# A change to a kernel

A Trainium2 kernel in Tile. Each change is traced through the code before it is run; then its result is given, and at the end why.

## The inputs

From the reference program:

~~~python
kernel_name = 'mk_hybrid_d2_jaxref_r8_632e92'
~~~

The reference program's inputs, by name, type and shape:

~~~text
L0_attn_a_X: float32 [2, 1024, 256]
L0_attn_a_Wq: float32 [256, 512]
L0_attn_a_Wk: float32 [256, 256]
L0_attn_a_Wv: float32 [256, 256]
L0_attn_a_Wo: float32 [512, 256]
L0_attn_b_Wq: float32 [256, 256]
L0_attn_b_Wk: float32 [256, 64]
L0_attn_b_Wv: float32 [256, 64]
L0_attn_b_Wproj: float32 [256, 256]
L0_ffn_W1: float32 [512, 256]
L0_ffn_b1: float32 [512]
L0_ffn_W2: float32 [512, 512]
L0_ffn_b2: float32 [512]
L0_ffn_W3: float32 [256, 512]
L0_ffn_b3: float32 [256]
L1_attn_a_Wq: float32 [256, 512]
L1_attn_a_Wk: float32 [256, 128]
L1_attn_a_Wv: float32 [256, 64]
L1_attn_a_Wo: float32 [256, 256]
L1_attn_a_lq1: float32 [16, 16]
L1_attn_a_lq2: float32 [16, 16]
L1_attn_a_lk1: float32 [16, 16]
L1_attn_a_lk2: float32 [16, 16]
L1_attn_a_rms_w: float32 [16]
L1_attn_b_Wq: float32 [256, 256]
L1_attn_b_Wk: float32 [256, 256]
L1_attn_b_Wv: float32 [256, 256]
L1_attn_b_Wo: float32 [256, 256]
L1_attn_b_Wbeta: float32 [256, 16]
L1_attn_b_ln_w: float32 [16, 16]
L1_attn_b_ln_b: float32 [16, 16]
L1_attn_b_Wg1: float32 [256, 16]
L1_attn_b_Wg2: float32 [16, 256]
L1_attn_b_norm_w: float32 [256]
L1_ffn_gate_W_packed: int32 [2048, 128]
L1_ffn_gate_scales: float32 [2048, 8]
L1_ffn_up_W_packed: int32 [2048, 128]
L1_ffn_up_scales: float32 [2048, 8]
L1_ffn_down_W_packed: int32 [256, 1024]
L1_ffn_down_scales: float32 [256, 64]
~~~

## The kernel

This version passes the check below. Parts that the changes do not touch are left out, as marked.

~~~python
import math
from contextlib import ExitStack
import numpy as np
import concourse.bass as bass
import concourse.tile as tile
from concourse import mybir
from concourse.masks import make_identity
F32 = mybir.dt.float32
I32 = mybir.dt.int32
BF16 = mybir.dt.bfloat16
AF = mybir.ActivationFunctionType
ALU = mybir.AluOpType
# ... lines 13 to 15 left out
B, T, C = 2, 1024, 256
NT = B * T
P = 128
NTT = NT // P
NB = T // P
# ... lines 21 to 30 left out
class Net:
    def __init__(self, ctx, tc, ins):
        self.tc, self.nc, self.ins = tc, tc.nc, ins
        self._flip = 0
        self.const = ctx.enter_context(tc.tile_pool(name="const", bufs=1))
# ... lines 36 to 42 left out
    def make_constants(self):
        nc, const = self.nc, self.const
        self.ident = const.tile([P, P], F32, name="ident")
        make_identity(nc, self.ident)
# ... lines 47 to 61 left out
        nc.vector.tensor_copy(self.ident_h, self.ident)
        nc.vector.tensor_copy(self.neg_h, self.neg)
        nc.vector.tensor_scalar(
            self.negT_h, self.tri, 1.0, -NEG, ALU.subtract, ALU.mult
# ... lines 66 to 77 left out
        at = 0
# ... lines 79 to 89 left out
    def load_rope(self, pool, name, d):
        t = pool.tile([P, 2, NB, d], F32, name=name)
        self.nc.scalar.dma_start(t, self.ins[name])
        return t[:, 0], t[:, 1]
    def copy(self, out, in_, scale=None):
        self._flip ^= 1
        if self._flip:
            if scale is None:
                self.nc.scalar.copy(out, in_)
            else:
                self.nc.scalar.activation(out, in_, AF.Copy, scale=scale)
        elif scale is None:
            self.nc.vector.tensor_copy(out, in_)
        else:
            self.nc.vector.tensor_scalar_mul(out, in_, scale)
    def layernorm_T(self, pool, work, psum, by_parity=False):
        nc = self.nc
        xT = pool.tile([P, 2, NT], F32, name="xnT")
        for b in range(B):
            st = work.tile([P, NB, 6], F32, tag="ln_st", name="ln_st")
            mv = work.tile([P, NB, 2], F32, tag="ln_mv", name="ln_mv")
            rstd = work.tile([P, NB], F32, tag="ln_rstd", name="ln_rstd")
            for i in range(NB):
                nc.vector.bn_stats(st[:, i, :], self.x[:, b * NB + i, :])
                nc.vector.bn_aggr(mv[:, i, :], st[:, i, :])
            nc.scalar.activation(rstd, mv[:, :, 1], AF.Sqrt, bias=self.eps[1e-5])
            nc.vector.reciprocal(rstd, rstd)
            for i in range(0, NB, 2):
                pt = psum.tile([P, 2, 2 * P], F32, tag="ln_t", name="ln_t")
                for j in range(2):
                    xn = work.tile([P, C], F32, tag="ln_xn", name="ln_xn")
                    nc.vector.tensor_scalar(
                        xn, self.x[:, b * NB + i + j, :], mv[:, i + j, 0:1],
                        rstd[:, i + j : i + j + 1], ALU.subtract, ALU.mult,
                    )
                    for kc in range(2):
                        src = xn[:, kc::2] if by_parity else xn[:, kc * P : (kc + 1) * P]
                        nc.tensor.transpose(pt[:, kc, j * P : (j + 1) * P], src, self.ident)
                t0 = (b * NB + i) * P
                self.copy(xT[:, :, t0 : t0 + 2 * P], pt)
        return xT
    def rsqrt(self, work, x, scale, add, tag):
        nc = self.nc
        y, z, w, n = (
            work.tile(list(x.shape), F32, tag=f"{tag}_{k}", name=f"rsq_{k}") for k in "yzwn"
        )
        k = (1024.0 / 27.0) ** 2
        nc.vector.tensor_scalar(n, x, k * scale, k * add, ALU.mult, ALU.add)
        nc.vector.tensor_scalar(
            y.bitcast(I32), n.bitcast(I32), -0.5, 1597463007.0, ALU.mult, ALU.add
        )
        nc.vector.tensor_tensor(z, y, y, ALU.mult)
        nc.vector.tensor_tensor(w, z, n, ALU.mult)
        nc.vector.scalar_tensor_tensor(z, w, -10.0 / 3.0, w, ALU.add, ALU.mult)
        nc.vector.scalar_tensor_tensor(y, z, 5.0, y, ALU.add, ALU.mult)
        nc.vector.tensor_tensor(z, y, y, ALU.mult)
# ... lines 146 to 164 stand in the diff
        nc = self.nc
        for b in range(B):
            for kc in range(2):
                src = xn[:, b, kc::2] if by_parity else xn[:, b, kc * P : (kc + 1) * P]
                nc.tensor.transpose(pt[:, kc, b * P : (b + 1) * P], src, self.ident)
        xT = work.tile([P, 2, B * P], F32, tag="xT", name="xT")
        nc.scalar.activation(xT, pt, AF.Copy, scale=-1.0)
        return xT
    def project(self, out, xT, tt, w, lo, hi):
        n = w.shape[1]
        for kc in range(n):
            self.nc.tensor.matmul(
                out, xT[:, kc, tt * P : (tt + 1) * P], w[:, kc, lo:hi],
                start=(kc == 0), stop=(kc == n - 1),
            )
    def add_projected(self, psum, work, y, i, tt, wo, bufs, bufs_t):
        nc = self.nc
        n = wo.shape[1]
        pt = psum.tile([P, 4, P], F32, tag="tp", name="yt_ps", bufs=bufs_t)
        for j in range(n):
            nc.tensor.transpose(pt[:, j, :], y[:, i, j * P : (j + 1) * P], self.ident)
        yT = work.tile([P, n, P], F32, tag="yT", name="yT")
        self.copy(yT, pt[:, 0:n, :])
        po = psum.tile([P, C], F32, tag="proj", name="po", bufs=bufs)
        for j in range(n):
            nc.tensor.matmul(po, yT[:, j, :], wo[:, j, :], start=(j == 0), stop=(j == n - 1))
        nc.vector.tensor_tensor(self.x[:, tt, :], self.x[:, tt, :], po, ALU.add)
    def rope(self, work, src, heads, d, cos, sin, halves, adds, tag):
        nc = self.nc
        t1 = work.tile([P, heads, d], F32, tag=f"{tag}1", name="rope1", bufs=1)
        t2 = work.tile([P, heads, d], F32, tag=f"{tag}2", name="rope2", bufs=1)
        s3 = src.rearrange("p (h d) -> p h d", d=d)
        nc.vector.tensor_tensor(
            t1, s3, cos.unsqueeze(1).to_broadcast([P, heads, d]), ALU.mult
        )
        for j in range(2):
            if halves:
                here = slice(j * d // 2, (j + 1) * d // 2)
                there = slice((1 - j) * d // 2, (2 - j) * d // 2)
            else:
                here, there = slice(j, d, 2), slice(1 - j, d, 2)
            nc.vector.tensor_tensor(
                t2[:, :, here], s3[:, :, there],
                sin[:, here].unsqueeze(1).to_broadcast([P, heads, d // 2]), ALU.mult,
# ... lines 209 to 211 left out
    def attn_a(self, w, wo, cos, sin):
        nc, tc = self.nc, self.tc
        with ExitStack() as ctx:
            big = ctx.enter_context(tc.tile_pool(name="a_big", bufs=1))
            work = ctx.enter_context(tc.tile_pool(name="a_work", bufs=2))
            with tc.tile_pool(name="a_ps_ln", bufs=2, space=PSUM) as ps:
                xT = self.layernorm_T(big, work, ps)
            ps = ctx.enter_context(tc.tile_pool(name="a_ps", bufs=1, space=PSUM))
# ... lines 220 to 224 left out
            for b in range(B):
                kT = big.tile([P, 2, T], F32, tag="kT", name="kT", bufs=2)
                v = big.tile([P, NB, 8, 32], F32, tag="v", name="v", bufs=2)
                for c in range(2):
                    inputs, next_rounds, next_outs = self.attn_a_chunk(pools, b, c, kT, v)
# ... lines 230 to 232 left out
    def attn_a_chunk(self, pools, b, c, kT, v):
        nc = self.nc
        ps, big, work, xT, w, wo, cos, sin, ones = pools
        NH, NKV, HD = 16, 8, 32
        qT = big.tile([P, 2, 2, 512], F32, tag="qT", name="qT", bufs=2)
        yT = big.tile([P, 4, 512], F32, tag="yT", name="yT", bufs=2)
        roped = {}
        def psum(name):
            return ps.tile([P, 2, 512], F32, tag="sc", name=name, bufs=3)
        def project(j):
            i = 4 * c + j
            pp = psum("pp")
            pq, pkv = pp[:, 0, :], pp[:, 1, :]
            self.project(pq, xT, b * NB + i, w, 0, 512)
            self.project(pkv, xT, b * NB + i, w, 512, 1024)
            qr = work.tile([P, 2, 2, 4, HD], F32, tag="qr", name="qr")
            kr = work.tile([P, NKV, HD], F32, tag="kr", name="kr")
            self.rope(work, pq, NH, HD, cos[:, i, :], sin[:, i, :], True,
                      [(qr[:, u].rearrange("p r s d -> p s r d"),
                        lambda t, u=u: t[:, 8 * u : 8 * u + 8, :].rearrange(
                            "p (s r) d -> p s r d", r=2)) for u in range(2)], "rq")
            self.rope(work, pkv[:, 0:256], NKV, HD, cos[:, i, :], sin[:, i, :], True,
                      [(kr, lambda t: t)], "rq")
            nc.scalar.copy(v[:, i], pkv[:, 256:512].rearrange("p (h d) -> p h d", d=HD))
            roped[j] = qr, kr
        def transpose(j):
            i = 4 * c + j
            qr, kr = roped[j]
            pt = psum("t_ps").rearrange("p a (n q) -> p (a n) q", q=P)
            for n in range(4):
                nc.tensor.transpose(pt[:, n, :], qr[:, n // 2, n % 2], self.ident)
            for u in range(2):
                nc.tensor.transpose(pt[:, 4 + u, :], kr[:, 4 * u : 4 * u + 4, :], self.ident)
            nc.scalar.copy(
                qT.rearrange("p u r t -> p (u r) t")[:, :, j * P : (j + 1) * P], pt[:, 0:4]
            )
            nc.vector.tensor_copy(kT[:, :, i * P : (i + 1) * P], pt[:, 4:6, :])
# ... lines 270 to 272 left out
        def scores(n):
            u, r, kb = order[n]
            q0 = max(512 * c, kb * P)
            m, off = 512 * (c + 1) - q0, q0 - 512 * c
            pr = work.tile([P, 4, 512], F32, tag="pr", name="pr", bufs=3)
            tiles = [psum("s") for _ in range(2)]
            for s in range(4):
                rows = slice(32 * s, 32 * s + 32)
                nc.tensor.matmul(
                    tiles[s // 2][:, s % 2, 0:m], kT[rows, u, kb * P : (kb + 1) * P],
                    qT[rows, u, r, off:512], start=True, stop=True,
                )
            for h in range(2):
                th = work.tile([P, 2, 512], F32, tag="th", name="th")
                nc.scalar.activation(
                    th[:, :, 0:m], tiles[h][:, :, 0:m], AF.Tanh, scale=1.0 / (16.0 * 50.0)
                )
                nc.scalar.activation(
                    pr[:, 2 * h : 2 * h + 2, off:512], th[:, :, 0:m], AF.Exp, scale=50.0
                )
                if kb >= 4 * c:
                    d = pr[:, 2 * h : 2 * h + 2, off : off + P]
                    nc.gpsimd.tensor_tensor(
                        d, d, self.tri.unsqueeze(1).to_broadcast([P, 2, P]), ALU.mult
                    )
            probs[n] = pr, off
        def weigh(n):
            u, r, kb = order[n]
            pr, off = probs.pop(n)
            if kb == 0:
                acc[0] = [ps.tile([P, 512], F32, tag=t, name=t) for t in ("py", "sm")]
            py, sm = acc[0]
            for out, s_of in ((py, True), (sm, False)):
# ... lines 306 to 311 left out
            if kb == end:
                turned = [work.tile([P, 16, 32], F32, tag=f"tn{k}", name="turned", bufs=1) for k in "ys"]
                for t, a in zip(turned, (py, sm)):
# ... lines 315 to 323 left out
        def both(n):
            if n < len(order):
                scores(n)
            if n > 0:
                weigh(n - 1)
        def output(j):
            po = psum("po")[:, 0, 0:C]
# ... lines 331 to 334 left out
            xs = self.x[:, b * NB + 4 * c + j, :]
# ... lines 336 to 343 left out
        return (
            inputs, [step(both, n) for n in range(len(order) + 1)],
            [step(output, j) for j in range(4)],
        )
    def ffn0(self, w1, w2, w3, b1, b2, b3):
        nc, tc = self.nc, self.tc
        with ExitStack() as ctx:
            big = ctx.enter_context(tc.tile_pool(name="f_big", bufs=1))
            work = ctx.enter_context(tc.tile_pool(name="f_work", bufs=2))
            ps = ctx.enter_context(tc.tile_pool(name="f_ps", bufs=2, space=PSUM))
            xT = self.layernorm_T(big, work, ps)
            for c in range(4):
                cols = slice(c * 512, (c + 1) * 512)
                h1 = work.tile([P, 4, 512], F32, tag="h1", name="h1")
                h2 = work.tile([P, 4, 512], F32, tag="h2", name="h2")
                for src, at, n, w, bias, dst in (
                    (xT, cols, 2, w1, b1, h1), (h1, slice(0, 512), 4, w2, b2, h2),
# ... lines 361 to 380 left out
    def attn_b(self, w, wo, cos, sin):
        nc, tc = self.nc, self.tc
        with ExitStack() as ctx:
            big = ctx.enter_context(tc.tile_pool(name="b_big", bufs=1))
            work = ctx.enter_context(tc.tile_pool(name="b_work", bufs=2))
            with tc.tile_pool(name="b_ps_ln", bufs=2, space=PSUM) as ps:
                xT = self.layernorm_T(big, work, ps)
            ps = ctx.enter_context(tc.tile_pool(name="b_ps", bufs=1, space=PSUM))
# ... lines 389 to 397 left out
            for b in range(B):
                kT = big.tile([P, T], F32, tag="kT", name="kT", bufs=2)
                v = big.tile([P, NB, 4, 32], F32, tag="v", name="v", bufs=2)
                nc.gpsimd.memset(v[:, :, :, 16:32], 1.0)
                for c in range(2):
                    first, next_second, next_outs = self.attn_b_chunk(
                        pools, b, c, kT, v, qpad[c]
# ... lines 405 to 408 left out
    def attn_b_chunk(self, pools, b, c, kT, v, qk):
        nc = self.nc
        ps, big, work, xT, w, wo, cos, sin, kpad = pools
        HD = 16
        qT = big.tile([P, 4, 512], F32, tag="qT", name="qT")
        qmT = big.tile([P, 4, 512], F32, tag="qmT", name="qmT", bufs=2)
        yT = big.tile([P, 2, 512], F32, tag="yT", name="yT", bufs=2)
        nm2 = work.tile([P, 4, 4, 4], F32, tag="nm2", name="nm2")
        def psum(name):
            return ps.tile([P, 512], F32, tag="sc", name=name, bufs=6)
        def project(j):
            i = 4 * c + j
            pp = psum("pp")
            self.project(pp[:, 0:384], xT, b * NB + i, w, 0, 384)
# ... lines 423 to 425 left out
            self.rope(
# ... lines 427 to 431 left out
                ], "rq",
# ... lines 433 to 436 left out
        def transposed(j, dst):
            pt = psum("qt_ps").rearrange("p (t q) -> p t q", q=P)
            for t in range(4):
                nc.tensor.transpose(pt[:, t, :], qk[:, j, t], self.ident)
            self.copy(dst[:, :, j * P : (j + 1) * P], pt)
        def transpose(j):
            i = 4 * c + j
            pt = psum("kt_ps")[:, 0:P]
            nc.tensor.transpose(pt, kpad[i % 2], self.ident)
            nc.scalar.copy(kT[:, i * P : (i + 1) * P], pt)
            transposed(j, qT)
        def highest(j, t, lo):
            i = 4 * c + j
            n = min(512, (i + 1) * P - lo)
            diag = lo + n == (i + 1) * P
            tiles = [psum("s1") for _ in range(4)]
            for g in range(4):
                rows = slice(32 * g, 32 * g + 32)
                nc.tensor.matmul(
                    tiles[g][:, 0:n], qT[rows, t, j * P : (j + 1) * P], kT[rows, lo : lo + n],
                    start=True, stop=not diag,
                )
            for g in range(4):
                if diag:
                    nc.tensor.matmul(
                        tiles[g][:, n - P : n], self.ident_h, self.neg_h, start=False, stop=True
                    )
                out = qk[:, j, t, g, HD : HD + 1] if lo == 0 else nm2[:, j, t, g : g + 1]
                nc.vector.tensor_reduce(out, tiles[g][:, 0:n], AX.X, ALU.max, negate=True)
        def maxima(j):
            if c == 1:
                m = qk[:, j, :, :, HD]
                nc.vector.tensor_tensor(m, m, nm2[:, j], ALU.min)
# ... lines 470 to 473 left out
        def scores(n):
            t, kb = order[n]
            q0 = max(512 * c, kb * P)
            m, off = 512 * (c + 1) - q0, q0 - 512 * c
            pr = work.tile([P, 4, 512], F32, tag="pr", name="pr", bufs=3)
            tiles = [psum("s2") for _ in range(4)]
            diag = kb >= 4 * c
            for g in range(4):
                rows = slice(32 * g, 32 * g + 32)
                nc.tensor.matmul(
                    tiles[g][:, 0:m], kT[rows, kb * P : (kb + 1) * P], qmT[rows, t, off:512],
                    start=True, stop=not diag,
                )
            for g in range(4):
                if diag:
                    nc.tensor.matmul(
                        tiles[g][:, 0:P], self.ident_h, self.negT_h, start=False, stop=True
                    )
                nc.scalar.activation(pr[:, g, off:512], tiles[g][:, 0:m], AF.Exp, scale=0.25)
            probs[n] = pr, off
# ... lines 494 to 497 left out
                acc[0] = ps.tile([P, 512], F32, tag="py", name="py", bufs=2)
# ... lines 499 to 506 left out
        def both(n):
            if n < len(order):
                scores(n)
            if n > 0:
                weigh(n - 1)
        def output(j):
            po = psum("po")[:, 0:C]
# ... lines 514 to 517 left out
            xs = self.x[:, b * NB + 4 * c + j, :]
# ... lines 519 to 522 left out
        for j in range(4):
# ... lines 524 to 526 left out
            quads = [
                step(highest, j, t, lo)
                for lo in range(0, (4 * c + j + 1) * P, 512) for t in range(4)
# ... lines 530 to 535 left out
        return (
            first, [step(both, n) for n in range(len(order) + 1)],
# ... lines 538 to 547 left out
        at = 16 * (t % 2)
# ... lines 549 to 556 left out
    def diff_lambda(self, ins):
        nc = self.nc
        nl = self.const.tile([P, 16], F32, name="neg_lam")
        with self.tc.tile_pool(name="lam", bufs=1) as pool:
# ... lines 561 to 570 left out
            nc.vector.tensor_tensor(nl, e[:, 1, :], e[:, 0, :], ALU.subtract)
            nc.vector.tensor_scalar_add(nl, nl, -(0.8 - 0.6 * math.exp(0.0)))
        return nl
    def attn_d_ffn1(self, w, wo, cos, sin, nlam, rms_w, deq):
        nc, tc = self.nc, self.tc
        NH, NKV, D = 16, 4, 16
        with ExitStack() as ctx:
            big = ctx.enter_context(tc.tile_pool(name="d_big", bufs=1))
            work = ctx.enter_context(tc.tile_pool(name="d_work", bufs=2))
            ps = ctx.enter_context(tc.tile_pool(name="d_ps", bufs=1, space=PSUM))
            nc.vector.tensor_scalar(
                wo, wo, rms_w, 1.0 - (0.8 - 0.6 * math.exp(0.0)), ALU.mult, ALU.mult
            )
            in_g = big.tile([P, 4], F32, name="in_g")
            nc.gpsimd.memset(in_g, 1.0)
            for pattern, base, cm in (([[-32, 4]], 0, 1), ([[32, 4]], 15, -1)):
                nc.gpsimd.affine_select(
                    out=in_g, in_=in_g, compare_op=ALU.is_ge, fill=0.0, base=base,
                    pattern=pattern, channel_multiplier=cm,
                )
            half = big.tile([P, 2], F32, name="half")
            nc.vector.tensor_reduce(half[:, 0:1], in_g, AX.X, ALU.add)
            nc.vector.tensor_scalar(half[:, 1:2], half[:, 0:1], -1.0, 1.0, ALU.mult, ALU.add)
            mask = big.tile([P, T], BF16, name="mask")
            nc.gpsimd.memset(mask[:, 0 : T - P], 0.0)
            nc.gpsimd.tensor_copy(mask[:, T - P : T], self.neg)
            ctx.enter_context(tc.manual_schedule(engines={mybir.EngineType.PE}))
            kT = [big.tile([P, 2, T], F32, name=f"kT{b}") for b in range(B)]
            v = [big.tile([P, NB, NKV, 32], F32, name=f"v{b}") for b in range(B)]
            for b in range(B):
                nc.gpsimd.memset(v[b][:, :, :, D:32], 1.0)
            pools = (ps, work, w, cos, sin, half, nlam, mask)
            at, pairs = {}, []
            def add(n, *steps):
                at.setdefault(max(n, -1), []).extend(steps)
            for i in range(NB):
                n = 16 * i
                tile_ = type("tile", (), {})()
                blocks = [
# ... lines 610 to 616 stand in the diff
                for _, units in blocks:
                    pairs.extend(units)
                n += 16
                normalize, project = self.attn_d_out(ps, work, tile_, wo, i)
                rows, turn, gate, gelu, up, down = self.ffn1_parts(ps, work, i, deq)
                add(n + 2, normalize)
                add(n + 4, project, rows)
                add(n + 6, turn)
                for k in range(4):
                    add(n + 7 + k, gate[2 * k], gate[2 * k + 1])
                    add(n + 12 + k, up[2 * k], up[2 * k + 1])
                add(n + 10, gelu)
                for k, step in zip((16, 17, 18, 19, 19, 20, 20, 21), down):
                    add(n + k, step)
            for n in range(-1, max(at) + 1):
                fill = at.get(n, [])
                if n < 0:
                    steps = fill
                else:
                    scores, _, _, _ = pairs[n] if n < len(pairs) else ([], None, [], [])
                    values = pairs[n - 3][3] if 0 <= n - 3 < len(pairs) else []
                    turns = pairs[n - 2][2] if 0 <= n - 2 < len(pairs) else []
                    differ = [pairs[n - 1][1]] if 0 <= n - 1 < len(pairs) else []
                    k = (len(fill) + 1) // 2
                    steps = (
                        scores[:1] + values + differ + fill[:k] + turns[:1] + scores[1:]
                        + turns[1:] + fill[k:]
                    )
                for step in steps:
# ... lines 646 to 652 stand in the diff
        return rows, turn
    def attn_d_block(self, pools, tile_, b, qb, kT, v):
        nc = self.nc
        ps, work, w, cos, sin, half, nlam, neg_row = pools
        NH, NKV, D = 16, 4, 16
        nk = (qb + 1) * P
        here = slice(qb * P, nk)
        both = qb < 4
        made, shared = {}, {}
        def psum(name):
            return ps.tile([P, 2, 512], F32, tag="sc", name=name, bufs=3)
        def project():
            pp = psum("pp")
# ... lines 666 to 692 stand in the diff
            own = {}
            def begin():
                bufs = (6, 4)
                if both:
                    p = [
                        work.tile([P, 2, 512], F32, tag=f"p{a}", name="p", bufs=bufs[a])
                        for a in range(2)
                    ]
                    own["p"] = [[p[a][:, h, 0:nk] for a in range(2)] for h in range(2)]
                else:
                    own["p"] = [
                        [
                            work.tile([P, T], F32, tag=f"p{a}", name="p", bufs=bufs[a])[:, 0:nk]
# ... lines 706 to 720 stand in the diff
                nc.scalar.activation(
                    own["p"][h][a], e, AF.Exp, bias=own["nm"][:, h, a : a + 1], scale=sign,
                    accum_out=own["sm"][:, h, a : a + 1],
# ... lines 724 to 733 stand in the diff
                    nc.vector.tensor_reduce(
                        own["nm"][:, h], tiles[h][:, :, 0:nk], AX.X, ALU.max, negate=True
                    )
# ... lines 737 to 757 stand in the diff
                nc.vector.reciprocal(rs, sm)
                nc.vector.tensor_tensor(ra, sm[:, :, 0], rs[:, :, 1], ALU.mult)
                for h in range(2):
                    head = 4 * (s + h) + t
                    p1 = own["p"][h][1]
                    nc.gpsimd.tensor_scalar(
                        p1, p1, ra[:, h : h + 1], nlam[:, head : head + 1], ALU.mult, ALU.mult
                    )
                    diag = p1[:, here]
                    nc.gpsimd.affine_select(
                        out=diag, in_=diag, compare_op=ALU.is_ge, fill=NEG, base=0,
                        pattern=[[-1, P]], channel_multiplier=1,
                    )
            def difference():
                md = own["md"]
                for h in range(2):
                    p0, p1 = own["p"][h]
                    nc.vector.tensor_tensor_reduce(
# ... lines 776 to 797 stand in the diff
            if t == 0:
                shared["py"] = ps.tile([P, 4, P], F32, tag="py", name="py")
            py = shared["py"]
            for kb in range(qb + 1):
                for g in range(4):
                    nc.tensor.matmul(
                        py[32 * g : 32 * g + 32, t, :], v[:, kb, g, :], shared[t, g][:, kb, :],
                        start=(kb == 0), stop=(kb == qb),
                    )
            if t == 3:
                if b == 0:
                    tile_.turned = work.tile(
                        [P, B, 4, 4, 32], F32, tag="turned", name="turned", bufs=1
                    )
                nc.vector.transpose(
                    tile_.turned[:, b].rearrange("p t n d -> p (t n d)"),
                    py.rearrange("p t q -> p (t q)"),
                )
        units = [pair(t, s) for t in range(4) for s in (0, 2)]
        for t in range(4):
            units[2 * t + 1][3].append(lambda t=t: weigh(t))
        return [project, transpose], units
    def attn_d_out(self, ps, work, tile_, wo, i):
        nc = self.nc
        def normalize():
            turned = tile_.turned
            flat = turned.rearrange("p b t n d -> p (b t n) d")
            sq = work.tile([P, 32, 16], F32, tag="pair", name="sq", bufs=1)
# ... lines 826 to 841 left out
            tile_.yT = work.tile([P, 4, P], F32, tag="yT", name="yT", bufs=1)
            nc.vector.transpose(
                tile_.yT.rearrange("p i q -> p (i q)"), pair.rearrange("p i n d -> p (i n d)")
            )
        def project():
            po = ps.tile([P, 2, 512], F32, tag="sc", name="po", bufs=3)[:, :, 0:C]
            for b in range(B):
                for u in range(2):
                    nc.tensor.matmul(
                        po[:, b], tile_.yT[:, 2 * b + u, :], wo[:, u, :],
                        start=(u == 0), stop=(u == 1),
                    )
                xs = self.x[:, b * NB + i, :]
                nc.vector.tensor_tensor(xs, xs, po[:, b], ALU.subtract)
        return normalize, project
    def dequantize(self, pool, name, packed, scales):
# ... lines 858 to 860 left out
        with tc.tile_pool(name=f"{name}_dq", bufs=2, side="right") as work:
            for lo in range(0, 2048, N):
                pk = work.tile([P, N], I32, tag="pk", name="pk")
                sc = work.tile([P, N], F32, tag="sc", name="sc")
                nc.sync.dma_start(pk, packed[:, lo : lo + N])
                for j in range(8):
                    nc.sync.dma_start(
                        sc[16 * j : 16 * j + 16, :],
                        scales[j, lo : lo + N].partition_broadcast(16),
                    )
                m = work.tile([P, 2, N], I32, tag="m", name="m")
                sg = work.tile([P, 2, N], I32, tag="sg", name="sg")
                for dst, mask in ((m, 7), (sg, 8)):
                    nc.vector.tensor_single_scalar(dst[:, 0, :], pk, mask, ALU.bitwise_and)
                    nc.vector.tensor_scalar(
                        dst[:, 1, :], pk, 4, mask, ALU.logical_shift_right, ALU.bitwise_and
                    )
                a = work.tile([P, 2, N], F32, tag="a", name="a")
                c = work.tile([P, 2, N], F32, tag="c", name="c")
                sign = work.tile([P, 2, N], F32, tag="sign", name="sign")
                nc.vector.tensor_scalar(a, m, 4.0, 0.0, ALU.subtract, ALU.max)
                nc.scalar.activation(c, m, AF.Relu, bias=self.minus12, scale=2.0)
                nc.scalar.activation(sign, sg, AF.Copy, bias=1.0, scale=-0.25)
                nc.gpsimd.tensor_tensor(a, a, c, ALU.add)
                nc.vector.tensor_tensor(a, a, m, ALU.add)
                nc.gpsimd.tensor_tensor(a, a, sign, ALU.mult)
                nc.vector.scalar_tensor_tensor(
                    out[:, :, lo : lo + N], a, 0.5,
                    sc.unsqueeze(1).to_broadcast([P, 2, N]), ALU.mult, ALU.mult,
                )
        return out
    def ffn1_parts(self, ps, work, i, deq):
        nc = self.nc
# ... lines 894 to 900 stand in the diff
            f.inter = work.tile([P, 16, B * P], F32, tag="inter", name="inter", bufs=1)
        def hidden(m2, w):
            ph = ps.tile([P, 2, 256], F32, tag="g", name="ph")
            for j in range(2):
                m = 2 * m2 + j
                for kc in range(2):
                    nc.tensor.matmul(
                        ph[:, j, :], w[:, kc, m * P : (m + 1) * P], f.xT[:, kc, :],
                        start=(kc == 0), stop=(kc == 1),
                    )
            out = f.inter[:, 2 * m2 : 2 * m2 + 2, :]
            if w is wg:
                nc.scalar.copy(out, ph)
            else:
                nc.vector.tensor_tensor(out, out, ph, ALU.mult)
        def gelu():
            nc.scalar.activation(f.inter, f.inter, AF.Gelu_apprx_tanh)
        def down(b, quarter):
            if b == quarter == 0:
                f.po = ps.tile([P, B, C], F32, tag="g", name="po")
            for m in range(4 * quarter, 4 * quarter + 4):
                nc.tensor.matmul(
                    f.po[:, b], f.inter[:, m, b * P : (b + 1) * P],
                    wd[:, m % 2, (m // 2) * C : (m // 2 + 1) * C],
                    start=(m == 0), stop=(m == 15),
                )
            if quarter == 3:
                xs = self.x[:, b * NB + i, :]
                nc.vector.tensor_tensor(xs, xs, f.po[:, b], ALU.add)
        return (
            rows, turn, [lambda m=m: hidden(m, wg) for m in range(8)], gelu,
# ... lines 932 to 934 left out
    def ttt_ffn1(self, w, deq):
        nc, tc = self.nc, self.tc
        D = 16
        with ExitStack() as ctx:
            big = ctx.enter_context(tc.tile_pool(name="t_big", bufs=1))
            work = ctx.enter_context(tc.tile_pool(name="t_work", bufs=2))
            ps = ctx.enter_context(tc.tile_pool(name="t_ps", bufs=1, space=PSUM))
# ... lines 942 to 946 left out
            nc.vector.tensor_reduce(
                t.pos, self.ident.rearrange("p (h c) -> p c h", c=16), AX.X, ALU.add
# ... lines 949 to 954 left out
            nc.vector.tensor_tensor(later, t.causal[:, 0:1], t.pos[:, 0:1], ALU.subtract)
            nc.vector.tensor_scalar(t.causal, t.causal, later, None, ALU.subtract)
            t.half = big.tile([P, 2], F32, name="half")
            nc.vector.tensor_reduce(
                t.half, self.ident.rearrange("p (h j c) -> p j h c", j=2, c=16), AX.XY, ALU.add
# ... lines 960 to 994 left out
            for i in range(NB):
                next_data, inputs = None, [lambda: None] * 9
                if i + 1 < NB:
# ... lines 998 to 1009 left out
                for n in range(8):
# ... lines 1011 to 1027 left out
                    if n == 7:
                        qh = work.tile([P, 8, 4, D], F32, tag="qh", name="qh")
                        nc.scalar.copy(qh, pq)
                        if i + 1 < NB:
# ... lines 1032 to 1039 left out
    def ttt_product(self, out, lhs, rhs, first, start_all=False):
        for g in range(4):
            for r in range(4):
                p = slice(32 * r, 32 * r + 32)
# ... lines 1044 to 1047 left out
    def ttt_inputs(self, i):
        nc, t = self.nc, self.t
        big, work, ps, dram = t.pools
        w = t.w
        D = 16
# ... lines 1053 to 1055 left out
        def begin():
            t_.xn = self.layernorm_rows(work, i)
        def turn():
            pt = gen("ln_t").rearrange("p (k t) -> p k t", k=2)
            t_.xT = self.layernorm_turn(work, pt, t_.xn, False)
        def to_diagonal(kind, src, scale):
            pt = gen("kq_t").rearrange("p (g n c) -> p n g c", g=4, c=D)
            for b in range(B):
                by_f = work.tile([P, 2, 8, D], F32, tag="by_f", name="by_f")
                nc.scalar.activation(
                    by_f.rearrange("p f h d -> p h f d"), src(b), AF.Copy, scale=scale
                )
                for f in range(2):
                    nc.tensor.transpose(
                        pt[:, :, 2 * b + f, :], by_f[:, f].rearrange("p h d -> p (h d)"),
                        self.ident,
                    )
            for j in range(2):
                nc.scalar.activation(
                    t_.kqT[:, :, kind, :, j, :], pt, AF.Copy, scale=t.half[:, j : j + 1]
                )
        def keys():
# ... lines 1078 to 1080 left out
            for b in range(B):
                pqk = gen("pqk")
                self.project(pqk, t_.xT, b, w["wqkv"], 0, 512)
                nc.scalar.activation(q[:, b], pqk[:, 0:C], AF.Tanh, scale=0.5)
# ... lines 1085 to 1151 left out
        def weights(pairs):
            ag, kq = t_.ag, t_.kq
            for pair in pairs:
# ... lines 1155 to 1162 left out
                at = slice(2 * pair, 2 * pair + 2)
# ... lines 1164 to 1172 left out
        def low_ranks():
            t_.low = []
            for name, m in (("th", w["wbeta"]), ("g1T", w["wg1"])):
# ... lines 1176 to 1182 left out
                if name == "th":
                    nc.scalar.activation(a, pe[0:16, 0:C], AF.Tanh, scale=0.5)
# ... lines 1185 to 1187 left out
        def rates():
# ... lines 1189 to 1196 left out
            own = work.tile([P, 2, B, 8, 16], F32, tag="own", name="own", bufs=1)
            nc.vector.tensor_tensor(
                own.rearrange("p f b n c -> p (f b n) c"),
# ... lines 1200 to 1202 left out
            nc.vector.tensor_reduce(
                eta.rearrange("p n (b f) -> p f b n", f=2), own, AX.X, ALU.add
# ... lines 1205 to 1213 left out
            nc.scalar.activation(sg.rearrange("p b c -> p (b c)"), pg, AF.Tanh, scale=0.5)
# ... lines 1215 to 1218 left out
    def ttt_step(self, n, data, last):
        nc, t = self.nc, self.t
        work, ps = t.pools[1:3]
        D = 16
        def tile_(name, shape=(P, 4, D), bufs=2):
# ... lines 1224 to 1233 left out
        sq, sm = tile_("k_sq"), tile_("var", (P, 4))
        nc.scalar.activation(sq, kh, AF.Square)
        nc.vector.tensor_reduce(sm, sq, AX.X, ALU.add)
        rstd = self.rsqrt(work, sm, 1.0 / D, 1e-6, "kr")
        hat, rate = tile_("hat"), tile_("rate", (P, 4))
        nc.vector.tensor_tensor(hat, kh, by_g(rstd), ALU.mult)
        gp = tile_("gp", (P, 2, 4, D))
# ... lines 1241 to 1244 left out
        m = tile_("m", (P, 2, 4))
# ... lines 1246 to 1250 left out
        vs = tile_("vs", bufs=3)
        nc.vector.tensor_tensor(vs, gw, by_g(rate), ALU.mult)
        return vs
    def ttt_outputs(self, i, data, qh):
        nc, t = self.nc, self.t
        big, work, ps, dram = t.pools
        D = 16
        o = work.tile([P, B, C], F32, tag="o", name="o")
        def heads(x):
            return x.rearrange("p b (h e) -> p (b h) e", e=D)
        def normalize():
# ... lines 1262 to 1272 left out
            for step in range(2):
                r = work.tile([P, 32], F32, tag="o_r", name="o_r")
                nc.scalar.activation(sq, o, AF.Square)
                nc.vector.tensor_reduce(r, heads(sq), AX.X, ALU.add)
                r = self.rsqrt(work, r, 1.0 / D, (1e-6, 4e-6)[step], "rk")
                nc.vector.tensor_tensor(
                    heads(o), heads(o), r.unsqueeze(2).to_broadcast([P, 32, D]), ALU.mult
# ... lines 1280 to 1286 left out
        def turn():
            pt = ps.tile([P, 2, B * P], F32, tag="gen", name="o_t", bufs=2)
            for b in range(B):
                for kc in range(2):
                    nc.tensor.transpose(
                        pt[:, kc, b * P : (b + 1) * P], o[:, b, kc * P : (kc + 1) * P], self.ident
                    )
            data.oT = work.tile([P, 2, B * P], F32, tag="xT", name="oT")
            nc.scalar.copy(data.oT, pt)
        def project():
            po = ps.tile([P, B, C], F32, tag="gen", name="po", bufs=2)
            for b in range(B):
                self.project(po[:, b], data.oT, b, t.w["wo"], 0, C)
                xs = self.x[:, b * NB + i, :]
                nc.vector.tensor_tensor(xs, xs, po[:, b], ALU.add)
        return [normalize, turn, project]
    def ffn1_tile(self, i, deq):
        nc, t = self.nc, self.t
        big, work, ps, dram = t.pools
# ... lines 1306 to 1308 left out
        def rows():
            f.xn = self.layernorm_rows(work, i)
        def turn():
            pt = ps.tile([P, 2, B * P], F32, tag="gen", name="ln_t", bufs=2)
            f.xT = self.layernorm_turn(work, pt, f.xn, True)
# ... lines 1314 to 1327 left out
        def down(b, half):
# ... lines 1329 to 1336 left out
            if half == 1:
                xs = self.x[:, b * NB + i, :]
                nc.vector.tensor_tensor(xs, xs, f.po[:, b], ALU.add)
        return [rows, turn] + [lambda m=m: hidden(m) for m in range(8)] + [
# ... lines 1341 to 1343 left out
def build(tc, ins, out, first=0, last=6):
    nc = tc.nc
    with ExitStack() as ctx:
# ... lines 1347 to 1358 left out
        with tc.tile_pool(name="w0", bufs=1) as w0:
# ... lines 1360 to 1365 left out
            w1, w2, w3 = (net.load_w(w0, f"w{i}", [ins[f"{p}W{i}T"]]) for i in (1, 2, 3))
# ... lines 1367 to 1409 left out
def _rope_tables(d, halves):
    f = np.float32
    inv = f(1.0) / np.power(f(10000.0), np.arange(0, d, 2, dtype=f) / f(d))
    ang = (np.arange(T, dtype=f)[:, None] * inv[None, :]).astype(np.float64)
# ... lines 1414 to 1416 left out
    else:
        c, s = np.stack([cos, cos], 2).reshape(T, d), np.stack([-sin, sin], 2).reshape(T, d)
    both = np.stack([c, s]).astype(f).reshape(2, NB, P, d)
    return np.ascontiguousarray(both.transpose(2, 0, 1, 3))
def arrange(inputs):
# ... lines 1422 to 1429 left out
    for i in (1, 2, 3):
        out[f"L0_ffn_W{i}T"] = a[f"L0_ffn_W{i}"].T
    for i in (1, 2):
        out[f"L0_ffn_b{i}"] = a[f"L0_ffn_b{i}"].reshape(4, P).T
# ... lines 1434 to 1445 left out
    out["L1_attn_b_norm_w"] = out["L1_attn_b_norm_w"].reshape(2, P).T
    for k in ("gate", "up"):
        for part in ("W_packed", "scales"):
            t = a[f"L1_ffn_{k}_{part}"].T
            t = t.reshape(-1, 8, P, 2).transpose(0, 1, 3, 2).reshape(-1, 2048)
            out[f"L1_ffn_{k}_{part.replace('W_', '')}"] = t
    t = a["L1_ffn_down_W_packed"].T.reshape(8, P, C).transpose(1, 0, 2)
    out["L1_ffn_down_packed"] = t.reshape(P, 2048)
    t = a["L1_ffn_down_scales"].T.reshape(8, 8, C).transpose(1, 0, 2)
# ... lines 1455 to 1459 left out
def program(arrays, first=0, last=6):
# ... lines 1461 to 1466 left out
    out = nc.dram_tensor("out", (B, T, C), F32, kind="ExternalOutput").ap()
# ... lines 1468 to 1476 left out
~~~

## The check

Each version is built for the chip and then run in the instruction-level simulator with its race detector on. The run must end, and the outputs must be finite and agree with the reference within bounds. A version can fail by a data race, a semaphore race, a deadlock, NaN or inf, wrong values, a read of memory that it has not written, or a refusal by the build. The simulator fills memory that was never written with NaN and refuses most reads of bytes that still belong to an earlier tile. Tile gives a tile its slot at its first write; tiles of one tag take their slots in the order in which the code first writes them, while other ready work may be reordered; a deadlock over slots is found when the kernel is built.

## Change 1, to the kernel above

~~~diff
--- before.py
+++ after.py
@@ -146,19 +146,21 @@
         nc.vector.tensor_tensor(w, z, n, ALU.mult)
         nc.vector.scalar_tensor_tensor(y, w, -64.0 / 3.0, y, ALU.add, ALU.mult)
         return y
-    def layernorm_rows(self, work, i):
+    def layernorm_rows(self, work, i, bufs=2):
         nc = self.nc
         st = work.tile([P, B, 6], F32, tag="ln_st", name="ln_st")
         mv = work.tile([P, B, 2], F32, tag="ln_mv", name="ln_mv")
         for b in range(B):
             nc.vector.bn_stats(st[:, b, :], self.x[:, b * NB + i, :])
             nc.vector.bn_aggr(mv[:, b, :], st[:, b, :])
+        mean = mv[:, :, 0]
+        nc.gpsimd.tensor_scalar(mean, mean, -1.0, 1.0, ALU.mult, ALU.mult)
         rstd = self.rsqrt(work, mv[:, :, 1], 1.0, 1e-5, "ln")
-        xn = work.tile([P, B, C], F32, tag="ln_xn", name="ln_xn")
+        xn = work.tile([P, B, C], F32, tag="ln_xn", name="ln_xn", bufs=bufs)
         for b in range(B):
             nc.gpsimd.tensor_scalar(
                 xn[:, b], self.x[:, b * NB + i, :], mv[:, b, 0:1], rstd[:, b : b + 1],
-                ALU.subtract, ALU.mult,
+                ALU.add, ALU.mult,
             )
         return xn
     def layernorm_turn(self, work, pt, xn, by_parity):
@@ -610,7 +612,7 @@
                     self.attn_d_block(pools, tile_, b, i, kT[b], v[b]) for b in range(B)
                 ]
                 for m, step in zip(
-                    (-15, -13, -11, -8, -5, -2),
+                    (-15, -13, -11, -8, -3, 1),
                     (*self.attn_d_inputs(ps, work, tile_, i), *blocks[0][0], *blocks[1][0]),
                 ):
                     add(n + m if i else -1, step)
@@ -646,7 +648,7 @@
                     step()
     def attn_d_inputs(self, ps, work, tile_, i):
         def rows():
-            tile_.xn = self.layernorm_rows(work, i)
+            tile_.xn = self.layernorm_rows(work, i, 1)
         def turn():
             pt = ps.tile([P, 2, 512], F32, tag="sc", name="ln_t", bufs=3)[:, :, 0:256]
             tile_.xT = self.layernorm_turn(work, pt, tile_.xn, False)
@@ -666,27 +668,32 @@
             pq, pkv = pp[:, 0, :], pp[:, 1, :]
             self.project(pq, tile_.xT, b, w, 0, 512)
             self.project(pkv[:, 0:192], tile_.xT, b, w, 512, 704)
-            qr = work.tile([P, 4, NKV, 32], F32, tag="qr", name="qr", bufs=1)
-            kr = work.tile([P, NKV, 32], F32, tag="kr", name="kr", bufs=1)
+            qr = work.tile([P, 4, NKV + 2, 32], F32, tag="qr", name="qr", bufs=1)
+            kr = work.tile([P, NKV + 2, 32], F32, tag="kr", name="kr", bufs=1)
             self.rope(
                 work, pq, NH, 32, cos[:, qb, :], sin[:, qb, :], False,
-                [(qr, lambda t: t.rearrange("p (g t) d -> p t g d", t=4))], "rq",
+                [(qr[:, :, 0:NKV], lambda t: t.rearrange("p (g t) d -> p t g d", t=4))], "rq",
             )
             self.rope(work, pkv[:, 0:128], NKV, 32, cos[:, qb, :], sin[:, qb, :], False,
-                      [(kr, lambda t: t)], "rq")
+                      [(kr[:, 0:NKV], lambda t: t)], "rq")
+            nc.gpsimd.tensor_scalar(
+                qr[:, :, NKV:], qr[:, :, 0:2], 1.0, 1.0, ALU.mult, ALU.mult
+            )
+            nc.gpsimd.tensor_scalar(kr[:, NKV:], kr[:, 0:2], 1.0, 1.0, ALU.mult, ALU.mult)
             nc.scalar.copy(
                 v[:, qb, :, 0:D], pkv[:, 128:192].rearrange("p (g d) -> p g d", d=D)
             )
             made["r"] = qr, kr
         def transpose():
             qr, kr = made["r"]
-            pt = psum("t_ps").rearrange("p a (n q) -> p (a n) q", q=P)
-            for t in range(4):
-                nc.tensor.transpose(pt[:, t, :], qr[:, t], self.ident)
-            nc.tensor.transpose(pt[:, 4, :], kr, self.ident)
-            qT = work.tile([P, 4, P], F32, tag="qT", name="qT")
-            nc.scalar.activation(qT, pt[:, 0:4, :], AF.Copy, scale=0.25)
+            qT = work.tile([P, 2, 4, P], F32, tag="qT", name="qT")
             for a in range(2):
+                pt = psum("t_ps").rearrange("p a (n q) -> p (a n) q", q=P)
+                heads = slice(2 * a, 2 * a + 4)
+                for t in range(4):
+                    nc.tensor.transpose(pt[:, t, :], qr[:, t, heads], self.ident)
+                nc.tensor.transpose(pt[:, 4, :], kr[:, heads], self.ident)
+                nc.scalar.activation(qT[:, a], pt[:, 0:4, :], AF.Copy, scale=0.25)
                 nc.vector.tensor_scalar_mul(kT[:, a, here], pt[:, 4, :], half[:, a : a + 1])
             made["q"] = qT
         def pair(t, s):
@@ -706,15 +713,20 @@
                             for a in range(2)
                         ] for _ in range(2)
                     ]
-                for k in ("nm", "sm", "rs"):
+                for k in ("nm", "nm2", "sm", "rs"):
                     own[k] = work.tile([P, 2, 2], F32, tag=k, name=k, bufs=4)
                 for k in ("ra", "md"):
                     own[k] = work.tile([P, 2], F32, tag=k, name=k, bufs=4)
-            def score(out, h, a, lo, hi):
-                rows = slice(32 * (s + h), 32 * (s + h) + 32)
-                nc.tensor.matmul(
-                    out, made["q"][rows, t, :], kT[rows, a, lo:hi], start=True, stop=not both
-                )
+            def scores(lo, hi):
+                tiles = [psum("e") for _ in range(2)]
+                for a in range(2):
+                    for h in range(2):
+                        r = 32 * ((s + h + 2 * a) % 4)
+                        nc.tensor.matmul(
+                            tiles[h][:, a, 0 : hi - lo], made["q"][r : r + 32, a, t, :],
+                            kT[r : r + 32, a, lo:hi], start=True, stop=not both,
+                        )
+                return tiles
             def mask(out):
                 nc.tensor.matmul(out, self.ident_h, self.neg_h, start=False, stop=True)
             def exponential(h, a, e, sign):
@@ -724,10 +736,7 @@
                 )
             def scores_small():
                 begin()
-                tiles = [psum("e") for _ in range(2)]
-                for a in range(2):
-                    for h in range(2):
-                        score(tiles[h][:, a, 0:nk], h, a, 0, nk)
+                tiles = scores(0, nk)
                 for h in range(2):
                     for a in range(2):
                         mask(tiles[h][:, a, here])
@@ -737,21 +746,23 @@
                     for a in range(2):
                         exponential(h, a, tiles[h][:, a, 0:nk], 1.0)
                 scale()
-            def scores_large(a):
-                if a == 0:
+            def scores_large(lo, hi):
+                if lo == 0:
                     begin()
-                tiles = [psum("e").rearrange("p a k -> p (a k)") for _ in range(2)]
-                for lo, hi in ((0, 512), (512, nk)):
-                    for h in range(2):
-                        score(tiles[h][:, lo:hi], h, a, lo, hi)
+                tiles = scores(lo, hi)
+                nm = own["nm"] if lo == 0 else own["nm2"]
                 for h in range(2):
-                    p = own["p"][h][a]
-                    nc.vector.tensor_tensor_reduce(
-                        p, tiles[h][:, 0:nk], neg_row[:, T - nk : T], -1.0, 3e38,
-                        ALU.add, ALU.min, own["nm"][:, h, a : a + 1],
-                    )
-                    exponential(h, a, p, -1.0)
-                if a == 1:
+                    for a in range(2):
+                        nc.vector.tensor_tensor_reduce(
+                            own["p"][h][a][:, lo:hi], tiles[h][:, a, 0 : hi - lo],
+                            neg_row[:, T - nk + lo : T - nk + hi], -1.0, 3e38,
+                            ALU.add, ALU.min, nm[:, h, a : a + 1],
+                        )
+                if hi == nk:
+                    nc.vector.tensor_tensor(own["nm"], own["nm"], nm, ALU.min)
+                    for a in range(2):
+                        for h in range(2):
+                            exponential(h, a, own["p"][h][a], -1.0)
                     scale()
             def scale():
                 sm, rs, ra = (own[k] for k in ("sm", "rs", "ra"))
@@ -776,22 +787,22 @@
                         p0, p0, p1, own["rs"][:, h, 0:1], -3e38, ALU.add, ALU.max,
                         md[:, h : h + 1],
                     )
+                nc.gpsimd.tensor_scalar(md, md, -1.0, 1.0, ALU.mult, ALU.mult)
                 for h in range(2):
                     p0 = own["p"][h][0]
-                    nc.gpsimd.tensor_scalar(
-                        p0, p0, md[:, h : h + 1], 1.0, ALU.subtract, ALU.mult
-                    )
+                    nc.gpsimd.tensor_scalar(p0, p0, md[:, h : h + 1], 1.0, ALU.add, ALU.mult)
             def turn(h):
                 dT = psum("dT").rearrange("p a (n q) -> p (a n) q", q=P)
                 for kb in range(qb + 1):
                     nc.tensor.transpose(
                         dT[:, kb, :], own["p"][h][0][:, kb * P : (kb + 1) * P], self.ident
                     )
-                pT = work.tile([P, NB, P], F32, tag="pT", name="pT", bufs=5)
+                pT = work.tile([P, NB, P], F32, tag="pT", name="pT", bufs=4)
                 nc.scalar.activation(pT[:, 0 : qb + 1, :], dT[:, 0 : qb + 1, :], AF.Exp)
                 shared[t, s + h] = pT
             return (
-                [scores_small] if both else [lambda: scores_large(0), lambda: scores_large(1)],
+                [scores_small] if both else
+                [lambda: scores_large(0, 512), lambda: scores_large(512, nk)],
                 difference, [lambda: turn(0), lambda: turn(1)], [],
             )
         def weigh(t):
@@ -894,7 +905,7 @@
         wg, wu, wd = deq
         f = type("ffn", (), {})()
         def rows():
-            f.xn = self.layernorm_rows(work, i)
+            f.xn = self.layernorm_rows(work, i, 1)
         def turn():
             pt = ps.tile([P, 2, 512], F32, tag="sc", name="ln_t", bufs=3)[:, :, 0:256]
             f.xT = self.layernorm_turn(work, pt, f.xn, True)
~~~

### Trace

1. The hunks, in diff order.
 - `layernorm_rows`: gains a `bufs` argument for tag `ln_xn`, a GpSimd in-place negation of `mv[:, :, 0]`, and `ALU.add` in place of `ALU.subtract`.
 - Step table: b=1 `project` moves from -5 to -3, and b=1 `transpose` from -2 to +1.
 - `attn_d_inputs` and `ffn1_parts`: `ln_xn` has one slot.
 - `project`: `qr` is [P,4,6,32] and `kr` [P,6,32], with two GpSimd copies of heads 0 and 1 into places 4 and 5.
 - `transpose`: two `sc` tiles in turn; `qT` is [P,2,4,P].
 - `begin`: new tag `nm2`.
 - `score` becomes `scores(lo, hi)`, with rotated rows.
 - `scores_large` splits over keys instead of over a.
 - `difference`: `md` is negated, then added.
 - `pT`: 5 slots become 4.

2. Does the negation keep the layer norm right? `bn_aggr` writes both columns of `mv[:, b, :]` for b=0 and 1. Then `nc.gpsimd.tensor_scalar(mean, mean, -1.0, 1.0, ...)` rewrites column 0, and `rsqrt` reads only column 1. The last op forms (x + (-mean))·rstd, which equals the old value. The operands are SBUF fp32, and the negation has two immediates; no PSUM is touched. GpSimd writing words interleaved with words VectorE reads is no overlap in bytes. Where one GpSimd op reads what the previous wrote, the partitions match, and Tile supplies the semaphores. The same holds for the calls in `ttt_inputs` and `ffn1_tile`, which keep two slots.

3. Can one `ln_xn` slot block? Attention rows for tile i run at 16i-15 and their `turn` at 16i-13. FFN rows of tile i-2 run at (16(i-2)+16)+4 = 16i-12, with `turn` at 16i-10. The next attention rows come at 16i+1. For i=2 that is 17, 19, 20, 22, then 33. For i=0 all input steps sit at -1, in list order. Each PE `turn` precedes the next writer in the manual PE order, so no reader lies behind its own successor.

4. Moved steps: are b=1 inputs ready? b=0 pairs are 16i..16i+7 and b=1 pairs 16i+8..16i+15. The b=1 `transpose` at 16i+1 sets `made["q"]` and `kT[1][..., here]` seven steps before first use. The `qr`/`kr` single slots: b=0 project 16i-11, transpose 16i-8; b=1 project 16i-3, transpose 16i+1; next project 16i+5. No overlap. `xT` has two slots: attention 16i-13 (last read 16i-3), FFN 16i-10 (last read at n+15 = 16i-1), attention 16i+3, FFN 16i+6. Each slot is read out before its reuse.

5. `qT`, two slots: i=0 takes both at step -1. b=0 of i=1 writes at step 8, after pair 7's scores were issued at step 7; b=1 of i=1 at step 17, after pair 15. The ACT writer therefore waits only on earlier PE work. Each round of `transpose` takes one `sc` tile of two banks: query blocks in bank 0, key block in bank 1. ACT reads one bank and VectorE the other.

6. Does the rotation match? `heads = slice(2 * a, 2 * a + 4)`: a=0 gives heads 0,1,2,3; a=1 gives places 2,3,4,5, which are heads 2,3,0,1. Head g stands at row 32·((g+2a)%4). The code takes `r = 32 * ((s + h + 2 * a) % 4)`: s=0,a=1 gives 64, 96; s=2,a=1 gives 0, 32. Queries and keys are rotated alike. `half[:, a]` depends on the partition modulo 32, so it is unchanged by a rotation of whole groups. Places 4 and 5 are written by the GpSimd copies, after the rope sums into 0:NKV and before the transposes. The copy AP is [P,4,2,32] on both sides.

7. Row tiles and banks: four matmuls now use four different row groups. The Trainium skill warns that different row tiles must not write one bank at once. The targets are `tiles[h][:, a, ...]`, bank a of a two-bank tile, so there are four distinct banks. The `mask` matmul uses all 128 rows, including the row group of the score matmul on that bank, with `start=False`; it follows in queue order and shares that row group. Widths stay at 512 or less, one bank each.

8. `scores_large`, qb=4 (nk=640): calls (0,512) and (512,640). Mask slices are 384:896, all zeros, and 896:1024, the `neg` part. qb=7: 0:512 zeros, and 512:1024 with `neg` at the end. The first call fills all four entries of `nm`, the second all four of `nm2`. Since 512 is never nk here, the min runs once, after both. Each p is written over 0:nk before `exponential` reads it. In the small branch `nm2` is created but neither written nor read, so it takes no slot and supplies no NaN.

9. The p slots, now that `p1` is first written one call earlier: at step n the first call needs two `p1` slots. Pair n-1 holds two until its `difference` later in the step; pair n-2's `difference` was issued at step n-1. Four suffice. For `p0`, pairs n, n-1 and n-2 make six; pair n-3 was turned at step n-1. The VectorE readers that free `sc` wait on no later PE instruction.

10. `pT` with four slots: pairs 2t and 2t+1 turn at steps 2t+2 and 2t+3, and `weigh(t)` runs at 2t+4. There `values` stands before `turns[:1]`, so all four blocks are consumed on PE before the next turn. Placing `values` after the turns would have closed a cycle; the printed order does not.

11. `md`: both columns are written by `tensor_tensor_reduce`, negated once, and added. The value equals the old subtraction.

12. Space: `qT` +4096, `qr` +1024, `kr` +256, `nm2` small; `pT` -4096, `ln_xn` -2048. The total shrinks. PSUM tags are unchanged: six banks of `sc`, one each for `py` and `g`.

13. Weighing: no fault stands. The riskiest access is the rotated read `kT[r : r + 32, a, lo:hi]`, closed by `heads = slice(2 * a, 2 * a + 4)` agreeing with `r`. Next is the four-slot `pT`, closed by `scores[:1] + values + differ`. The forecast is a pass, with a small remainder for the unprinted adds in `rope`.

Verdict before the run: it passes the check (chance of passing: 88 in 100).

### Result

The version passed the check. It also gave the right result on a Trainium2 chip.

## Why change 1 passed

A near version deadlocked:

~~~text
DeadlockException: Deadlock detected!
Tile qT_9697 (needed by I-9704, InstActivation from kernel.py::696) is waiting for a slot of tag 'qT' (without tag= or offset=, a tile's tag is its name) of pool 'd_work' (bufs=2); all of that tag's slots are held by qT_8885, qT_9361.
Tile e_9731 (needed by I-9733, InstMatmult from kernel.py::725) is waiting for a slot of tag 'sc' of pool 'd_ps' (bufs=3); all of that tag's slots are held by e_9730, t_ps_9698, t_ps_9706.
If the tiles on a line above must be live at the same time, raise bufs= for their tag or give some of them another tag.
  line 1485, in kernel: nc = program(arrays)
  line 1479, in program: with tile.TileContext(nc) as tc:
~~~

From that version to this one:

~~~diff
--- before.py
+++ after.py
@@ -613,5 +613,5 @@
                 ]
                 for m, step in zip(
-                    (-15, -13, -11, -8, -5, -2),
+                    (-15, -13, -11, -8, -3, 1),
                     (*self.attn_d_inputs(ps, work, tile_, i), *blocks[0][0], *blocks[1][0]),
                 ):
~~~

The place most easily broken is the two-slot tag `qT`. Its slots alternate between b=0 and b=1. With `(-15, -13, -11, -8, -3, 1)` the b=1 `transpose` runs at step 16i+1, after the scores of pair 16i-1, the last reader of the previous tile's b=1 `qT`. The ACT copy into the new tile therefore waits only on earlier PE work.

At `-2` that copy is queued with scores of the old `qT` still to come. The message shows the cycle: `qT_9697` finds both slots held by `qT_8885` (likely the previous b=1) and `qT_9361` (likely the next b=0). Until ACT can write, `t_ps_9698` and `t_ps_9706` stay in two of the three `sc` slots. `e_9730` has the third, so `e_9731` gets none, and the scores that would release `qT_8885` cannot finish. PE order is fixed by `manual_schedule`.

The kernel before the change also had `-2`, but it made one `t_ps` per transpose, likely leaving two `sc` slots for the two `e` tiles. The rule comes from the code and the message: a copy whose slot waits on later work in the fixed PE order must leave that work enough `sc` slots; waiting only on earlier work is the safe case.

The trace in hindsight. The forecast was right. Step 5 decided it: b=0 of i=1 writes at step 8, after pair 7's scores, and b=1 at step 17, after pair 15; recounting 16-8 and 16+1 gives the same. Step 5 also counted one `sc` tile per round, the second half of the near version's cycle. Step 13 named the rotated `kT` read as riskiest; the deadlocked run points to `qT`. The result settles the remainder kept for the unprinted adds in `rope`, in the simulator and on the chip. The trace named no fault. The counts and orders in the steps hold, but one remark in step 10 does not follow from the code: placing `values` after the turns would make the ACT copy into `pT` wait on a later `weigh`, yet the two `dT` tiles hold only two of the three `sc` slots and `weigh` takes none, so no cycle is shown.

To carry over. When a step under a fixed PE order starts to hold more PSUM slots, find the last reader of the SBUF slot its evacuation writes into, and check that this reader is issued before the step.
